# A change to a kernel

A Trainium2 kernel in raw Bass. Each change is traced through the code before it is run; then its result is given, and at the end why.

## The inputs

The reference program's inputs, by name, type and shape:

~~~text
x: float32 [5000, 128]
src: int32 [165000]
dst: int32 [165000]
edge_attr_100: float32 [165000, 100]
edge_weight: float32 [165000]
L0_gnn_mlp_w1: float32 [6, 100, 128]
L0_gnn_mlp_b1: float32 [6, 128]
L0_gnn_mlp_w2: float32 [6, 128, 128]
L0_gnn_mlp_b2: float32 [6, 128]
L0_gnn_conv_w1: float32 [6, 128, 128]
L0_gnn_conv_w2: float32 [6, 128, 128]
L0_gnn_conv_b2: float32 [6, 128]
L0_gnn_lin_w: float32 [6, 128, 128]
L0_gnn_lin_b: float32 [6, 128]
~~~

## The kernel

This version passes the check below. Parts that the changes do not touch are left out, as marked.

~~~python
from contextlib import ExitStack
import concourse.bass as bass
from concourse import mybir
ALU = mybir.AluOpType
ACT = mybir.ActivationFunctionType
AX = mybir.AxisListType
F32 = mybir.dt.float32
BF16 = mybir.dt.bfloat16
I32 = mybir.dt.int32
P = 128
TILE = 128
CHUNK_TILES = 8
HALF_TILES = 4
HALF = HALF_TILES * TILE
CHUNK = CHUNK_TILES * TILE
UNROLL = 6
SUM_BANKS = 3
SEGMENT_ROUNDS = 3
LAST_ROUNDS = 2
WINDOW = 128
BANK = 512
CUTOFF = 10.0
PI = 3.141592653589793
LOG2 = 0.6931471805599453
CLAMP = 30.0
EPS = 1e-5
PARTS = 3
W1, W2, CW1, CW2, LW, B1, CB2, LB, WEIGHT_COLS = 0, 128, 256, 384, 512, 640, 641, 642, 643
def gnn_resnorm(nc, x_t, x_rows, src_idx, dst_idx, edge_len, attr_t, weights, b2_rows, out):
    layers = weights.shape[0] - 1
    chunks, attrs, _ = attr_t.shape
    tiles = chunks * CHUNK_TILES
    nodes_pad = x_t.shape[1]
    nodes = out.shape[0]
    blocks = nodes_pad // P
    groups = nodes_pad // BANK
    rounds = chunks // UNROLL
    segments = groups - 2
    spare_rounds = rounds - segments * SEGMENT_ROUNDS - LAST_ROUNDS
    segment_chunks = SEGMENT_ROUNDS * UNROLL
    last_chunk = (rounds - LAST_ROUNDS) * UNROLL
    windows = nodes_pad // WINDOW
    halves = 2 * chunks
    steps = halves + 1
    lins = halves + 2
    assert rounds * UNROLL == chunks and spare_rounds >= 0 and layers % 2 == 0
    xf_rows = [nc.dram_tensor(f"xf_rows{p}", [nodes_pad, P], F32, kind="Internal").ap() for p in range(2)]
    with ExitStack() as ctx:
        def sb(name, shape, dt=F32):
            return ctx.enter_context(nc.sbuf_tensor(name, shape, dt))
        def sem(name):
            return ctx.enter_context(nc.semaphore(name))
        def bank(name):
            return ctx.enter_context(nc.psum_tensor(name, [P, BANK], F32))
        dst_sb = sb("dst_sb", [P, tiles], I32)
        dst_f = sb("dst_f", [P, tiles])
        dst_rel = sb("dst_rel", [P, tiles + CHUNK_TILES])
        cut = sb("cut", [P, tiles + CHUNK_TILES])
        cut_tmp = sb("cut_tmp", [P, tiles])
        angle = sb("angle", [P, tiles])
        h_t = sb("h_t", [P, nodes_pad])
        agg_t = sb("agg_t", [P, nodes_pad + WINDOW])
        xf_sb = sb("xf_sb", [P, nodes_pad])
        w_sb = [sb(f"w_sb{p}", [P, WEIGHT_COLS]) for p in range(2)]
# ... lines 65 to 68 left out
        b2_parts = sb("b2_parts", [P, layers + 1, P], BF16)
# ... lines 70 to 74 left out
        ones_row = sb("ones_row", [1, P])
        ones = sb("ones", [P, P], BF16)
# ... lines 77 to 83 left out
        xg = [sb(f"xg{u}", [P, CHUNK_TILES * P]) for u in range(UNROLL)]
        src_now = [sb(f"src_now{u}", [P, CHUNK_TILES], I32) for u in range(UNROLL)]
# ... lines 86 to 90 left out
        msg = [sb(f"msg{s}", [P, HALF]) for s in range(2)]
        dst_now = sb("dst_now", [P, CHUNK_TILES])
        n_cl = sb("n_cl", [P, BANK])
        n_e = sb("n_e", [P, BANK])
        n_l = sb("n_l", [P, BANK])
        n_ssp = sb("n_ssp", [P, BANK])
        h_now = sb("h_now", [P, BANK])
        mean = sb("mean", [P, blocks])
        var = sb("var", [P, blocks])
        std = sb("std", [P, blocks])
        rstd = sb("rstd", [P, blocks])
        p_lin = [bank(f"p_lin{s}") for s in range(2)]
        p_w = [bank(f"p_w{s}") for s in range(2)]
        p_agg = [bank(f"p_agg{u}") for u in range(SUM_BANKS)]
        p_node = bank("p_node")
        loads = sem("loads")
        consts = sem("consts")
        xt_loaded = sem("xt_loaded")
        xr_loaded = sem("xr_loaded")
        w_loaded = sem("w_loaded")
        attr_loaded = [sem(f"attr_loaded{u}") for u in range(UNROLL)]
        src_loaded = [sem(f"src_loaded{u}") for u in range(UNROLL)]
        gathered = [sem(f"gathered{u}") for u in range(UNROLL)]
        prep = sem("prep")
        sin_done = sem("sin_done")
        bases_spread = sem("bases_spread")
# ... lines 117 to 125 left out
        msg_done = sem("msg_done")
# ... lines 127 to 139 left out
        xf_product = sem("xf_product")
        xf_copied = sem("xf_copied")
        xf_stored = sem("xf_stored")
        h_rows = sem("h_rows")
        z_added = sem("z_added")
        z_summed = sem("z_summed")
        z_centred = sem("z_centred")
        z_squared = sem("z_squared")
        var_summed = sem("var_summed")
        var_ready = sem("var_ready")
        std_ready = sem("std_ready")
        rstd_ready = sem("rstd_ready")
        z_normed = sem("z_normed")
        out_done = sem("out_done")
        turns = {e: sem(f"turns_{e}") for e in ("pool", "act", "dve", "pe")}
        w1 = [w[0:attrs, W1:W1 + P] for w in w_sb]
        w2, cw1, cw2, lw = ([w[:, c:c + P] for w in w_sb] for c in (W2, CW1, CW2, LW))
        b1, cb2, lb = ([w[:, c:c + 1] for w in w_sb] for c in (B1, CB2, LB))
        xf_dram = [x.rearrange("(g j p) f -> g p j f", j=4, p=P) for x in xf_rows]
        LIN_FREE, MSG_FREE, ADD_FREE, H_FREE = 2 * UNROLL, 2 * UNROLL, SUM_BANKS, 1
        SSP_FREE = SCATTER_FREE = 2
        PREP_CONSTS, PREP_OFF = 11, 29
        def wait_alone(eng, name, semaphore, value):
            eng.wait_ge(semaphore, value)
            eng.sem_inc(turns[name], 1)
        def both_paths(eng, run):
            eng.wait_ge(flag_ready, 1)
            is_far = eng.value_load(far_flag[0:1, 0:1], min_val=0, max_val=1)
            with eng.If(is_far == 0):
                run(False)
            with eng.Else():
                run(True)
        def edge_rounds(eng, body, node_step, is_far, l):
            def run(first, count):
                with eng.Fori(0, count) as r:
                    for u in range(UNROLL):
                        body(first + r, u)
            with eng.Fori(0, segments) as k:
                run(k * SEGMENT_ROUNDS, SEGMENT_ROUNDS)
                if not is_far:
                    node_step(k, l * chunks + (k + 1) * segment_chunks)
            if is_far:
                run(segments * SEGMENT_ROUNDS, spare_rounds + LAST_ROUNDS)
                with eng.Fori(0, groups) as k:
                    node_step(k, (l + 1) * chunks)
            else:
                run(segments * SEGMENT_ROUNDS, spare_rounds)
                node_step(groups - 2, l * chunks + last_chunk)
                run(rounds - LAST_ROUNDS, LAST_ROUNDS)
                node_step(groups - 1, (l + 1) * chunks)
        def group_of(tile, k):
            return tile[:, bass.ds(k * BANK, BANK)]
        block = ctx.enter_context(nc.Block())
        @block.sync
        def _(sp):
            sp.dma_start(dst_sb[:, :], dst_idx).then_inc(loads, 16)
            sp.dma_start(cut_tmp[:, :], edge_len).then_inc(loads, 16)
            sp.dma_start(w_sb[0][:, :], weights[0]).then_inc(w_loaded, 16)
            sp.dma_start(b2_sb[:, :, :], b2_rows).then_inc(loads, 16)
            sp.dma_start(h_t[:, :], x_t).then_inc(xt_loaded, 16)
            def load_attr(u, c, reads):
                sp.wait_ge(lin_done, reads)
                sp.dma_start(attr_sb[u][0:attrs, :], attr_t[bass.ds(c, 1), :, :].rearrange("a p w -> (a p) w")
                             ).then_inc(attr_loaded[u], 16)
            with sp.Fori(0, layers) as l:
                with sp.Fori(0, rounds) as i:
                    for u in range(UNROLL):
                        c = i * UNROLL + u
                        sp.wait_ge(msg_done, l * halves + 2 * c + 2)
                        sp.dma_start(src_now[u][:, :], src_idx[bass.ds(c, 1), :, :].rearrange("a p t -> (a p) t")
                                     ).then_inc(src_loaded[u], 16)
                        load_attr(u, c, l * lins + 2 * c + 2)
            load_attr(0, 0, layers * lins + 2)
            sp.wait_ge(agg_zeroed, groups * (layers + 1))
            sp.dma_start(agg_t[:, 0:nodes_pad], x_rows.rearrange("p b f -> p (b f)")).then_inc(xr_loaded, 16)
            for g in range(groups):
                sp.wait_ge(z_normed, g + 1)
                rows = min(nodes - g * BANK, BANK)
                whole = rows // P
                z = xf_sb[:, g * BANK:(g + 1) * BANK].rearrange("p (j f) -> p j f", f=P)
                sp.dma_start(out[g * BANK:g * BANK + whole * P, :].rearrange("(j p) f -> p j f", p=P),
                             z[:, 0:whole, :]).then_inc(out_done, 16)
                if rows % P:
                    sp.dma_start(out[g * BANK + whole * P:nodes, :],
                                 z[0:rows % P, whole, :]).then_inc(out_done, 16)
            sp.wait_ge(out_done, 16 * (groups + (1 if nodes % P else 0)))
        @block.gpsimd
        def _(pool):
            nc.gpsimd.iota(node_no[:, :], [[1, WINDOW]], base=0, channel_multiplier=0,
                           allow_small_or_imprecise_dtypes=True).then_inc(consts, 1)
            nc.gpsimd.iota(diag_no[:, :], [[1, P]], base=0, channel_multiplier=-1,
                           allow_small_or_imprecise_dtypes=True).then_inc(consts, 1)
            bound = segments * segment_chunks
            nc.gpsimd.iota(final_nodes[:, 0:bound], [[BANK, segments], [0, segment_chunks]], base=0,
                           channel_multiplier=0, allow_small_or_imprecise_dtypes=True).then_inc(consts, 1)
            nc.gpsimd.iota(final_nodes[:, bound:last_chunk], [[0, last_chunk - bound]], base=segments * BANK,
                           channel_multiplier=0, allow_small_or_imprecise_dtypes=True).then_inc(consts, 1)
            nc.gpsimd.iota(final_nodes[:, last_chunk:], [[0, chunks - last_chunk]], base=(segments + 1) * BANK,
                           channel_multiplier=0, allow_small_or_imprecise_dtypes=True).then_inc(consts, 1)
            with pool.Fori(0, layers // 2) as m:
                for p in range(2):
                    l = 2 * m + p
                    wait_alone(pool, "pool", xf_stored, 16 * groups * (l + 1))
                    with pool.Fori(0, rounds) as i:
                        for u in range(UNROLL):
                            pool.wait_ge(msg_done, l * halves + 2 * (i * UNROLL + u) + 2)
                            wait_alone(pool, "pool", src_loaded[u], 16 * (l * rounds + i + 1))
                            for t in range(CHUNK_TILES):
                                nc.gpsimd.indirect_dma_start(
                                    out=xg[u][:, t * P:(t + 1) * P], out_offset=None, in_=xf_rows[p],
                                    in_offset=bass.IndirectOffsetOnAxis(ap=src_now[u][:, t:t + 1], axis=0),
                                ).then_inc(gathered[u], 16)
        @block.scalar
        def _(act):
            act.wait_ge(prep, 2)
            nc.scalar.activation(angle[:, :], cut[:, 0:tiles], ACT.Sin, bias=half_pi[:, :],
                                 scale=-PI / (2 * CUTOFF)).then_inc(sin_done, 1)
            nc.scalar.preload_act_table_set("natural_log_exp_and_others")
            for g in range(groups):
                act.wait_ge(xf_product, g + 1)
                nc.scalar.copy(xf_sb[:, g * BANK:(g + 1) * BANK], p_lin[g % 2][:, :]).then_inc(xf_copied, 1)
                act.wait_ge(xf_copied, g + 1)
                act.dma_start(xf_dram[0][g], xf_sb[:, g * BANK:(g + 1) * BANK].rearrange("p (j f) -> p j f", f=P)
                              ).then_inc(xf_stored, 16)
            def layers_of(is_far):
                with act.Fori(0, layers // 2) as m:
                    for p in range(2):
                        l = 2 * m + p
                        act.dma_start(w_sb[1 - p][:, :], weights[bass.ds(l + 1, 1), :, :].rearrange("a p w -> (a p) w")
                                      ).then_inc(w_loaded, 16)
                        def exp_ln(s, no):
                            act.wait_ge(clamp_done, no)
                            nc.scalar.activation(e_x[s][:, :], x_cl[s][:, :], ACT.Exp).then_inc(exp_done, 1)
                            act.wait_ge(exp_done, no)
                            nc.scalar.activation(l_x[s][:, :], e_x[s][:, :], ACT.Ln, bias=half_col[:, :],
                                                 scale=0.5).then_inc(ln_done, 1)
                        def body(i, u):
                            q = 2 * (i * UNROLL + u)
                            exp_ln(1, l * steps + q + 2)
                            exp_ln(0, l * steps + q + 3)
                        def node_step(k, _):
                            n = l * groups + k + 1
                            act.wait_ge(node_clamp, n)
                            nc.scalar.activation(n_e[:, :], n_cl[:, :], ACT.Exp).then_inc(node_exp, 1)
                            act.wait_ge(node_exp, n)
                            nc.scalar.activation(n_l[:, :], n_e[:, :], ACT.Ln, bias=half_col[:, :],
                                                 scale=0.5).then_inc(node_ln, 1)
                            act.wait_ge(h_done, n)
                            nc.scalar.copy(group_of(h_t, k), h_now[:, :]).then_inc(h_kept, 1)
                            act.wait_ge(xf_product, groups + n)
                            nc.scalar.copy(group_of(xf_sb, k), p_node[:, :]).then_inc(xf_copied, 1)
                            act.wait_ge(xf_copied, groups + n)
                            act.dma_start(xf_dram[1 - p][bass.ds(k, 1)].rearrange("a p j f -> p (a j) f"),
                                          group_of(xf_sb, k).rearrange("p (j f) -> p j f", f=P)
                                          ).then_inc(xf_stored, 16)
                        exp_ln(0, l * steps + 1)
                        edge_rounds(act, body, node_step, is_far, l)
            both_paths(act, layers_of)
            act.wait_ge(var_ready, 1)
            nc.scalar.activation(std[:, :], var[:, :], ACT.Sqrt).then_inc(std_ready, 1)
        @block.vector
        def _(dve):
            step = [0]
            def stepped(ins):
                step[0] += 1
                ins.then_inc(prep, 1)
                dve.wait_ge(prep, step[0])
            dve.sem_inc(lin_done, LIN_FREE)
            dve.sem_inc(ssp_done, SSP_FREE)
            dve.sem_inc(msg_done, MSG_FREE)
            dve.sem_inc(scattered, SCATTER_FREE)
            dve.sem_inc(agg_added, ADD_FREE)
            dve.sem_inc(h_kept, H_FREE)
            dve.wait_ge(loads, 48)
            stepped(nc.vector.memset(half_pi[:, :], PI / 2))
            stepped(nc.vector.tensor_scalar(cut[:, 0:tiles], cut_tmp[:, :], 0.0, CUTOFF, ALU.max, ALU.min))
            stepped(nc.vector.memset(cut[:, tiles:], 0.0))
            stepped(nc.vector.memset(dst_rel[:, tiles:], 0.0))
            stepped(nc.vector.memset(half_col[:, :], 0.5))
            stepped(nc.vector.memset(ones_row[:, :], 1.0))
            stepped(nc.vector.memset(zeros[:, :], 0.0))
            stepped(nc.vector.memset(agg_t[:, :], 0.0))
            dve.sem_inc(agg_zeroed, groups)
            stepped(nc.vector.tensor_copy(dst_f[:, :], dst_sb[:, :]))
            dve.wait_ge(consts, 5)
            stepped(nc.vector.tensor_scalar(ident[:, :], diag_no[:, :], 0.0, None, ALU.is_equal))
            stepped(nc.vector.memset(ones[:, :], 1.0))
            assert step[0] == PREP_CONSTS
            stepped(nc.vector.memset(b2_parts[:, :, :], 0.0))
            for i in range(PARTS):
                stepped(nc.vector.tensor_copy(b2_cut[:, :, :], b2_sb[:, :, :]))
                stepped(nc.vector.scalar_tensor_tensor(
                    out=b2_parts[:, :, :], in0=b2_cut[:, :, :], scalar=ident[:, i:i + 1], in1=b2_parts[:, :, :],
                    op0=ALU.mult, op1=ALU.add))
                if i < PARTS - 1:
# ... lines 335 to 340 left out
            stepped(nc.vector.tensor_tensor(cut[:, 0:tiles], cut[:, 0:tiles], angle[:, :], ALU.mult))
            dve.wait_ge(bases_spread, 1)
            stepped(nc.vector.tensor_tensor(
                dst_rel[:, 0:tiles].rearrange("p (c t) -> p c t", t=CHUNK_TILES),
# ... lines 345 to 355 left out
            stepped(nc.vector.tensor_reduce(far_parts[:, 1:2], early[:, :], AX.X, ALU.max))
            nc.vector.tensor_reduce(far_flag[:, :], far_parts[:, :], AX.X, ALU.max).then_inc(flag_ready, 1)
            def layers_of(is_far):
                with dve.Fori(0, layers // 2) as m:
                    for p in range(2):
                        l = 2 * m + p
                        def clamp(s, q):
                            dve.wait_ge(lin_done, l * lins + q + 1 + LIN_FREE)
                            nc.vector.tensor_scalar(x_cl[s][:, :], p_lin[s][:, :], b1[p], CLAMP,
                                                    ALU.add, ALU.min).then_inc(clamp_done, 1)
                        def make_ssp(s, no):
                            dve.wait_ge(ln_done, no)
                            nc.vector.scalar_tensor_tensor(
                                out=ssp[s][:, :], in0=p_lin[s][:, :], scalar=b1m[p][:, :], in1=l_x[s][:, :],
                                op0=ALU.add, op1=ALU.max).then_inc(ssp_done, 1)
                        def hot_rows(s, tile, rel_ap, at, some=range(HALF_TILES)):
                            for t in some:
                                ins = nc.vector.tensor_scalar(
                                    onehot[s][:, t, :], node_no[:, :], rel_ap(at + t),
                                    cut[:, bass.ds(tile + t, 1)], ALU.is_equal, ALU.mult)
                            if HALF_TILES - 1 in some:
                                ins.then_inc(hot_done, 1)
                        def near_hot(s, q, some=range(HALF_TILES)):
                            if 0 in some:
                                dve.wait_ge(scattered, l * halves + q - 1 + SCATTER_FREE)
                            hot_rows(s, q * HALF_TILES, lambda t: dst_rel[:, bass.ds(t, 1)], q * HALF_TILES, some)
                        def body(i, u):
                            c = i * UNROLL + u
                            no = l * chunks + c
                            for s in range(2):
                                q = 2 * c + s
                                clamp(1 - s, q + 1)
                                if not is_far:
                                    near_hot(1 - s, q + 1, range(HALF_TILES // 2))
                                dve.wait_ge(w_done, l * halves + q + 1)
                                if s == 0:
                                    dve.wait_ge(gathered[u], 16 * CHUNK_TILES * (l * rounds + i + 1))
                                nc.vector.tensor_tensor(msg[s][:, :], p_w[s][:, :], xg[u][:, s * HALF:(s + 1) * HALF],
                                                        ALU.mult).then_inc(msg_done, 1)
                                if not is_far:
                                    near_hot(1 - s, q + 1, range(HALF_TILES // 2, HALF_TILES))
                                make_ssp(1 - s, l * steps + q + 2)
                            if not is_far:
                                base = dve.value_load(dst_sb[0:1, bass.ds(c * CHUNK_TILES, 1)],
                                                      min_val=0, max_val=nodes - 1)
                                dve.wait_ge(scattered, l * halves + 2 * c + 2 + SCATTER_FREE)
                                add(u, base, no + 1)
                                return
                            nc.vector.tensor_copy(dst_now[:, :], dst_f[:, bass.ds(c * CHUNK_TILES, CHUNK_TILES)]
                                                  ).then_inc(shift_done, 1)
                            wait_alone(dve, "dve", shift_done, no * (windows + 1) + 1)
                            with dve.Fori(0, windows) as w:
                                n = no * windows + w
                                for s in range(2):
                                    hot_rows(s, c * CHUNK_TILES + s * HALF_TILES,
                                             lambda t: dst_now[:, t:t + 1], s * HALF_TILES)
                                dve.wait_ge(hot_done, 2 * n + 2)
                                nc.vector.tensor_scalar(dst_now[:, :], dst_now[:, :], float(WINDOW), None,
                                                        ALU.subtract).then_inc(shift_done, 1)
                                dve.wait_ge(shift_done, no * (windows + 1) + w + 2)
                                dve.wait_ge(scattered, 2 * n + 2 + SCATTER_FREE)
                                add(u, w * WINDOW, n + 1)
                        def add(u, at, n):
                            now = agg_t[:, bass.ds(at, WINDOW)]
                            nc.vector.tensor_tensor(now, p_agg[u % SUM_BANKS][:, 0:WINDOW], now, ALU.add).then_inc(agg_added, 1)
                            wait_alone(dve, "dve", agg_added, n + ADD_FREE)
                        def node_step(k, _):
                            n = l * groups + k + 1
                            dve.wait_ge(node_lin, n)
                            nc.vector.tensor_scalar(n_cl[:, :], p_node[:, :], cb2[p], CLAMP,
                                                    ALU.add, ALU.min).then_inc(node_clamp, 1)
                            nc.vector.tensor_copy(group_of(agg_t, k), zeros[:, :]).then_inc(agg_zeroed, 1)
                            dve.wait_ge(node_ln, n)
                            nc.vector.scalar_tensor_tensor(
                                out=n_ssp[:, :], in0=p_node[:, :], scalar=cb2m[p][:, :], in1=n_l[:, :],
                                op0=ALU.add, op1=ALU.max).then_inc(node_ssp, 1)
                            dve.wait_ge(h_kept, n - 1 + H_FREE)
                            dve.wait_ge(node_out, n)
                            nc.vector.scalar_tensor_tensor(
                                out=h_now[:, :], in0=p_node[:, :], scalar=lb[p], in1=group_of(h_t, k),
                                op0=ALU.add, op1=ALU.add).then_inc(h_done, 1)
                            wait_alone(dve, "dve", agg_zeroed, groups + n)
                        dve.wait_ge(w_loaded, 16 * (l + 1))
                        nc.vector.tensor_scalar(b1m[p][:, :], b1[p], LOG2, None, ALU.subtract).then_inc(bias_ready, 1)
                        nc.vector.tensor_scalar(cb2m[p][:, :], cb2[p], LOG2, None, ALU.subtract).then_inc(bias_ready, 1)
                        dve.wait_ge(bias_ready, 2 * (l + 1))
                        clamp(0, 0)
                        make_ssp(0, l * steps + 1)
                        if not is_far:
                            near_hot(0, 0)
                        edge_rounds(dve, body, node_step, is_far, l)
            both_paths(dve, layers_of)
            dve.wait_ge(xr_loaded, 16)
            dve.wait_ge(xf_stored, 16 * groups * (layers + 1))
            shape = [P, 4, P]
            for g in range(groups):
                z = xf_sb[:, g * BANK:(g + 1) * BANK].rearrange("p (j f) -> p j f", f=P)
                cols = slice(4 * g, 4 * g + 4)
                x_rows_now = agg_t[:, g * BANK:(g + 1) * BANK].rearrange("p (j f) -> p j f", f=P)
                squares = msg[g % 2][:, :].rearrange("p (j f) -> p j f", f=P)
                dve.wait_ge(h_rows, g + 1)
                nc.vector.tensor_tensor(z, p_w[g % 2][:, :].rearrange("p (j f) -> p j f", f=P), x_rows_now,
                                        ALU.add).then_inc(z_added, 1)
                dve.wait_ge(z_added, g + 1)
                nc.vector.tensor_reduce(mean[:, cols], z, AX.X, ALU.add).then_inc(z_summed, 1)
                dve.wait_ge(z_summed, g + 1)
                nc.vector.scalar_tensor_tensor(
                    out=z, in0=mean[:, cols].unsqueeze(2).to_broadcast(shape), scalar=-1.0 / P, in1=z,
                    op0=ALU.mult, op1=ALU.add).then_inc(z_centred, 1)
                dve.wait_ge(z_centred, g + 1)
                nc.vector.tensor_tensor(squares, z, z, ALU.mult).then_inc(z_squared, 1)
                dve.wait_ge(z_squared, g + 1)
                nc.vector.tensor_reduce(var[:, cols], squares, AX.X, ALU.add).then_inc(var_summed, 1)
            dve.wait_ge(var_summed, groups)
            nc.vector.tensor_scalar(var[:, :], var[:, :], 1.0 / P, EPS, ALU.mult, ALU.add).then_inc(var_ready, 1)
            dve.wait_ge(std_ready, 1)
            nc.vector.reciprocal(rstd[:, :], std[:, :]).then_inc(rstd_ready, 1)
            dve.wait_ge(rstd_ready, 1)
            for g in range(groups):
                z = xf_sb[:, g * BANK:(g + 1) * BANK].rearrange("p (j f) -> p j f", f=P)
                nc.vector.tensor_tensor(z, z, rstd[:, 4 * g:4 * g + 4].unsqueeze(2).to_broadcast(shape),
                                        ALU.mult).then_inc(z_normed, 1)
        @block.tensor
        def _(pe):
            pe.wait_ge(prep, PREP_CONSTS)
            nc.tensor.matmul(p_agg[0][:, 0:chunks], ones_row[:, :], dst_f[0:1, 0:tiles:CHUNK_TILES],
                             start=True, stop=True).then_inc(bases_spread, 1)
            pe.wait_ge(w_loaded, 16)
            pe.wait_ge(xt_loaded, 16)
            for g in range(groups):
                if g >= 2:
                    pe.wait_ge(xf_copied, g - 1)
                for j in range(4):
                    b = 4 * g + j
                    mm = nc.tensor.matmul(p_lin[g % 2][:, j * P:(j + 1) * P], h_t[:, b * P:(b + 1) * P], cw1[0],
                                          start=True, stop=True)
                mm.then_inc(xf_product, 1)
            pe.wait_ge(xf_copied, groups)
            pe.wait_ge(prep, PREP_OFF)
            nc.tensor.transpose(p_agg[1][0:1, 0:P], off[:, :], ident[:, :]).then_inc(off_turned, 1)
            def layers_of(is_far):
                with pe.Fori(0, layers // 2) as m:
                    for p in range(2):
                        l = 2 * m + p
                        def lin(u, s, q):
                            pe.wait_ge(ssp_done, l * steps + q - 1 + SSP_FREE)
                            nc.tensor.matmul(p_lin[s][:, :], w1[p], attr_sb[u][0:attrs, s * HALF:(s + 1) * HALF],
                                             start=True, stop=True).then_inc(lin_done, 1)
                        def bias(s, messages):
                            pe.wait_ge(msg_done, messages + MSG_FREE)
                            nc.tensor.matmul(p_w[s][:, :].rearrange("p (j f) -> p j f", f=P), ones[:, :],
                                             b2_parts[:, bass.ds(l, 1), :].to_broadcast([P, HALF_TILES, P]),
                                             start=True, stop=False, skip_group_check=True)
                        def scatter(u, s, start, stop):
                            for t in range(HALF_TILES):
                                mm = nc.tensor.matmul(p_agg[u % SUM_BANKS][:, 0:WINDOW], msg[s][:, t * TILE:(t + 1) * TILE],
                                                      onehot[s][:, t, :], start=(start and t == 0),
                                                      stop=(stop and t == HALF_TILES - 1))
                            mm.then_inc(scattered, 1)
                        def body(i, u):
                            c = i * UNROLL + u
                            no = l * chunks + c
                            for s in range(2):
                                q = 2 * c + s
                                pe.wait_ge(ssp_done, l * steps + q + 1 + SSP_FREE)
                                for t in range(HALF_TILES):
                                    cols = slice(t * TILE, (t + 1) * TILE)
                                    mm = nc.tensor.matmul(p_w[s][:, cols], ssp[s][:, cols], w2[p], start=False,
                                                          stop=(t == HALF_TILES - 1), skip_group_check=True)
                                mm.then_inc(w_done, 1)
                                nxt = (u + 1) % UNROLL
                                if s == 0:
                                    pe.wait_ge(attr_loaded[nxt], 16 * (l * rounds + i + 1 + (nxt == 0)))
                                lin(nxt, s, q + 2)
                                bias(1 - s, l * halves + q)
                                if is_far:
                                    continue
                                if s == 0:
                                    pe.wait_ge(agg_added, no + 1)
                                pe.wait_ge(hot_done, l * steps + q + 1)
                                pe.wait_ge(msg_done, l * halves + q + 1 + MSG_FREE)
                                scatter(u, s, s == 0, s == 1)
                            if is_far:
                                wait_alone(pe, "pe", msg_done, l * halves + 2 * c + 2 + MSG_FREE)
                                with pe.Fori(0, windows) as w:
                                    n = no * windows + w
                                    pe.wait_ge(agg_added, n + ADD_FREE)
                                    for s in range(2):
                                        pe.wait_ge(hot_done, 2 * n + s + 1)
                                        scatter(u, s, s == 0, s == 1)
                        def node_step(k, chunks_before):
                            n = l * groups + k + 1
                            pe.wait_ge(agg_added, chunks_before * (windows if is_far else 1) + ADD_FREE)
                            pe.wait_ge(xf_copied, groups + n - 1)
                            nc.tensor.matmul(p_node[:, :], cw2[p], group_of(agg_t, k),
                                             start=True, stop=True).then_inc(node_lin, 1)
                            pe.wait_ge(node_ssp, n)
                            nc.tensor.matmul(p_node[:, :], lw[p], n_ssp[:, :],
                                             start=True, stop=True).then_inc(node_out, 1)
                            pe.wait_ge(w_loaded, 16 * (l + 2))
                            pe.wait_ge(h_done, n)
                            for j in range(4):
                                mm = nc.tensor.matmul(p_node[:, j * P:(j + 1) * P], h_now[:, j * P:(j + 1) * P],
                                                      cw1[1 - p], start=True, stop=True)
                            mm.then_inc(xf_product, 1)
# ... lines 561 to 569 left out
            for g in range(groups):
                if g >= 2:
                    pe.wait_ge(z_added, g - 1)
                for j in range(4):
                    b = 4 * g + j
                    mm = nc.tensor.transpose(p_w[g % 2][:, j * P:(j + 1) * P], h_t[:, b * P:(b + 1) * P], ident[:, :])
                mm.then_inc(h_rows, 1)
def kernel(x, src, dst, edge_attr_100, edge_weight, L0_gnn_mlp_w1, L0_gnn_mlp_b1, L0_gnn_mlp_w2, L0_gnn_mlp_b2,
# ... lines 578 to 583 left out
    edges = np.asarray(src).shape[0]
    layers, attrs, _ = np.asarray(L0_gnn_mlp_w1).shape
# ... lines 586 to 588 left out
    def by_tile(a, fill):
        a = np.asarray(a)
        return np.ascontiguousarray(np.pad(a, (0, edges_pad - edges), constant_values=fill).reshape(-1, P).T)
    x_pad = np.pad(x, ((0, nodes_pad - nodes), (0, 0)))
    attr = np.pad(np.asarray(edge_attr_100), ((0, edges_pad - edges), (0, 0)))
    weights = np.zeros((layers + 1, P, WEIGHT_COLS), np.float32)
# ... lines 595 to 602 left out
    arrays = {
        "x_t": np.ascontiguousarray(x_pad.T),
        "x_rows": np.ascontiguousarray(x_pad.reshape(-1, P, P).transpose(1, 0, 2)),
        "src_idx": np.ascontiguousarray(by_tile(src, 0).reshape(P, -1, CHUNK_TILES).transpose(1, 0, 2)),
        "dst_idx": by_tile(dst, nodes - 1),
        "edge_len": by_tile(edge_weight, 2 * CUTOFF),
        "attr_t": np.ascontiguousarray(attr.reshape(-1, CHUNK, attrs).transpose(0, 2, 1)),
        "weights": weights,
        "b2_rows": np.ascontiguousarray(np.pad(np.tile(np.asarray(L0_gnn_mlp_b2)[None], (PARTS, 1, 1)),
                                               ((0, P - PARTS), (0, 1), (0, 0)))),
    }
    nc = bacc.Bacc("TRN2", target_bir_lowering=False, num_devices=1)
    args = [nc.dram_tensor(n, a.shape, mybir.dt.from_np(a.dtype), kind="ExternalInput").ap() for n, a in arrays.items()]
    out = nc.dram_tensor("out", (nodes, width), F32, kind="ExternalOutput").ap()
    gnn_resnorm(nc, *args, out)
    r = run_bass_kernel_spmd(nc, [arrays], core_ids=[0])
    return r.results[0]["out"]
~~~

## The check

Each version is built for the chip and then run in the instruction-level simulator with its race detector on. The run must end, and the outputs must be finite and agree with the reference within bounds. A version can fail by a data race, a semaphore race, a deadlock, NaN or inf, wrong values, a read of memory that it has not written, or a refusal by the build. The simulator fills memory that was never written with NaN and refuses most reads of bytes that still belong to an earlier tile. The race detector takes semaphore waits and drains, with what follows from them, as order. Queue order serves between TensorE's matmuls and transposes, except in the row-tile case below; on another engine it does not order a compute instruction's write after an earlier compute instruction's read, whatever the distance. It also counts as data races, when nothing orders them, two engines on one PSUM bank and 32-partition quadrant, reads included; two matmuls from different row tiles of one tiling mode into one bank and quadrant; and two Pool instructions in which different Q7 cores both read or both write the same 16 partitions, the cores being counted from each operand's start partition. A wait on an engine's compute instruction covers its earlier compute instructions. Most reads of SBUF or PSUM bytes last written under another tensor's name are refused, padding included.

## Change 1, to the kernel above

~~~diff
--- before.py
+++ after.py
@@ -19,6 +19,7 @@
 LAST_ROUNDS = 2
 WINDOW = 128
 BANK = 512
+XT_GROUPS = 2
 CUTOFF = 10.0
 PI = 3.141592653589793
 LOG2 = 0.6931471805599453
@@ -26,7 +27,7 @@
 EPS = 1e-5
 PARTS = 3
 W1, W2, CW1, CW2, LW, B1, CB2, LB, WEIGHT_COLS = 0, 128, 256, 384, 512, 640, 641, 642, 643
-def gnn_resnorm(nc, x_t, x_rows, src_idx, dst_idx, edge_len, attr_t, weights, b2_rows, out):
+def gnn_resnorm(nc, edges, x_t, x_rows, src_idx, dst_idx, edge_len, attr_t, weights, b2_rows, out):
     layers = weights.shape[0] - 1
     chunks, attrs, _ = attr_t.shape
     tiles = chunks * CHUNK_TILES
@@ -43,7 +44,8 @@
     halves = 2 * chunks
     steps = halves + 1
     lins = halves + 2
-    assert rounds * UNROLL == chunks and spare_rounds >= 0 and layers % 2 == 0
+    pad_tiles = tiles - -(-edges // TILE)
+    assert rounds * UNROLL == chunks and spare_rounds >= 0 and pad_tiles < CHUNK_TILES and layers % 2 == 0
     xf_rows = [nc.dram_tensor(f"xf_rows{p}", [nodes_pad, P], F32, kind="Internal").ap() for p in range(2)]
     with ExitStack() as ctx:
         def sb(name, shape, dt=F32):
@@ -95,17 +97,19 @@
         n_l = sb("n_l", [P, BANK])
         n_ssp = sb("n_ssp", [P, BANK])
         h_now = sb("h_now", [P, BANK])
-        mean = sb("mean", [P, blocks])
+        sums = sb("sums", [P, blocks, 6])
+        mean_var = sb("mean_var", [P, blocks, 2])
         var = sb("var", [P, blocks])
         std = sb("std", [P, blocks])
         rstd = sb("rstd", [P, blocks])
+        shift = sb("shift", [P, blocks])
         p_lin = [bank(f"p_lin{s}") for s in range(2)]
         p_w = [bank(f"p_w{s}") for s in range(2)]
         p_agg = [bank(f"p_agg{u}") for u in range(SUM_BANKS)]
         p_node = bank("p_node")
         loads = sem("loads")
         consts = sem("consts")
-        xt_loaded = sem("xt_loaded")
+        xt_loaded = [sem(f"xt_loaded{i}") for i in range(-(-groups // XT_GROUPS))]
         xr_loaded = sem("xr_loaded")
         w_loaded = sem("w_loaded")
         attr_loaded = [sem(f"attr_loaded{u}") for u in range(UNROLL)]
@@ -143,13 +147,12 @@
         h_rows = sem("h_rows")
         z_added = sem("z_added")
         z_summed = sem("z_summed")
-        z_centred = sem("z_centred")
-        z_squared = sem("z_squared")
-        var_summed = sem("var_summed")
+        var_known = sem("var_known")
         var_ready = sem("var_ready")
         std_ready = sem("std_ready")
         rstd_ready = sem("rstd_ready")
-        z_normed = sem("z_normed")
+        shift_ready = sem("shift_ready")
+        z_normed = [sem(f"z_normed{i}") for i in range(2)]
         out_done = sem("out_done")
         turns = {e: sem(f"turns_{e}") for e in ("pool", "act", "dve", "pe")}
         w1 = [w[0:attrs, W1:W1 + P] for w in w_sb]
@@ -158,7 +161,7 @@
         xf_dram = [x.rearrange("(g j p) f -> g p j f", j=4, p=P) for x in xf_rows]
         LIN_FREE, MSG_FREE, ADD_FREE, H_FREE = 2 * UNROLL, 2 * UNROLL, SUM_BANKS, 1
         SSP_FREE = SCATTER_FREE = 2
-        PREP_CONSTS, PREP_OFF = 11, 29
+        PREP_CLIPPED, PREP_CONSTS, PREP_OFF = 11, 12, 29
         def wait_alone(eng, name, semaphore, value):
             eng.wait_ge(semaphore, value)
             eng.sem_inc(turns[name], 1)
@@ -174,29 +177,36 @@
                 with eng.Fori(0, count) as r:
                     for u in range(UNROLL):
                         body(first + r, u)
+            def run_last():
+                for u in range(UNROLL):
+                    body(rounds - 1, u)
             with eng.Fori(0, segments) as k:
                 run(k * SEGMENT_ROUNDS, SEGMENT_ROUNDS)
                 if not is_far:
                     node_step(k, l * chunks + (k + 1) * segment_chunks)
             if is_far:
-                run(segments * SEGMENT_ROUNDS, spare_rounds + LAST_ROUNDS)
+                run(segments * SEGMENT_ROUNDS, spare_rounds + LAST_ROUNDS - 1)
+                run_last()
                 with eng.Fori(0, groups) as k:
                     node_step(k, (l + 1) * chunks)
             else:
                 run(segments * SEGMENT_ROUNDS, spare_rounds)
                 node_step(groups - 2, l * chunks + last_chunk)
-                run(rounds - LAST_ROUNDS, LAST_ROUNDS)
+                run(rounds - LAST_ROUNDS, LAST_ROUNDS - 1)
+                run_last()
                 node_step(groups - 1, (l + 1) * chunks)
         def group_of(tile, k):
             return tile[:, bass.ds(k * BANK, BANK)]
         block = ctx.enter_context(nc.Block())
         @block.sync
         def _(sp):
+            sp.dma_start(w_sb[0][:, :], weights[0]).then_inc(w_loaded, 16)
+            for g in range(0, groups, XT_GROUPS):
+                cols = slice(g * BANK, min(g + XT_GROUPS, groups) * BANK)
+                sp.dma_start(h_t[:, cols], x_t[:, cols]).then_inc(xt_loaded[g // XT_GROUPS], 16)
             sp.dma_start(dst_sb[:, :], dst_idx).then_inc(loads, 16)
             sp.dma_start(cut_tmp[:, :], edge_len).then_inc(loads, 16)
-            sp.dma_start(w_sb[0][:, :], weights[0]).then_inc(w_loaded, 16)
             sp.dma_start(b2_sb[:, :, :], b2_rows).then_inc(loads, 16)
-            sp.dma_start(h_t[:, :], x_t).then_inc(xt_loaded, 16)
             def load_attr(u, c, reads):
                 sp.wait_ge(lin_done, reads)
                 sp.dma_start(attr_sb[u][0:attrs, :], attr_t[bass.ds(c, 1), :, :].rearrange("a p w -> (a p) w")
@@ -213,7 +223,7 @@
             sp.wait_ge(agg_zeroed, groups * (layers + 1))
             sp.dma_start(agg_t[:, 0:nodes_pad], x_rows.rearrange("p b f -> p (b f)")).then_inc(xr_loaded, 16)
             for g in range(groups):
-                sp.wait_ge(z_normed, g + 1)
+                sp.wait_ge(z_normed[g % 2], g // 2 + 1)
                 rows = min(nodes - g * BANK, BANK)
                 whole = rows // P
                 z = xf_sb[:, g * BANK:(g + 1) * BANK].rearrange("p (j f) -> p j f", f=P)
@@ -240,18 +250,23 @@
                 for p in range(2):
                     l = 2 * m + p
                     wait_alone(pool, "pool", xf_stored, 16 * groups * (l + 1))
-                    with pool.Fori(0, rounds) as i:
+                    def gather(i, u, pads):
+                        pool.wait_ge(msg_done, l * halves + 2 * (i * UNROLL + u) + 2)
+                        wait_alone(pool, "pool", src_loaded[u], 16 * (l * rounds + i + 1))
+                        for t in range(CHUNK_TILES - pads):
+                            nc.gpsimd.indirect_dma_start(
+                                out=xg[u][:, t * P:(t + 1) * P], out_offset=None, in_=xf_rows[p],
+                                in_offset=bass.IndirectOffsetOnAxis(ap=src_now[u][:, t:t + 1], axis=0),
+                            ).then_inc(gathered[u], 16)
+                    with pool.Fori(0, rounds - 1) as i:
                         for u in range(UNROLL):
-                            pool.wait_ge(msg_done, l * halves + 2 * (i * UNROLL + u) + 2)
-                            wait_alone(pool, "pool", src_loaded[u], 16 * (l * rounds + i + 1))
-                            for t in range(CHUNK_TILES):
-                                nc.gpsimd.indirect_dma_start(
-                                    out=xg[u][:, t * P:(t + 1) * P], out_offset=None, in_=xf_rows[p],
-                                    in_offset=bass.IndirectOffsetOnAxis(ap=src_now[u][:, t:t + 1], axis=0),
-                                ).then_inc(gathered[u], 16)
+                            gather(i, u, 0)
+                    for u in range(UNROLL - 1):
+                        gather(rounds - 1, u, 0)
+                    gather(rounds - 1, UNROLL - 1, pad_tiles)
         @block.scalar
         def _(act):
-            act.wait_ge(prep, 2)
+            act.wait_ge(prep, PREP_CLIPPED)
             nc.scalar.activation(angle[:, :], cut[:, 0:tiles], ACT.Sin, bias=half_pi[:, :],
                                  scale=-PI / (2 * CUTOFF)).then_inc(sin_done, 1)
             nc.scalar.preload_act_table_set("natural_log_exp_and_others")
@@ -297,6 +312,12 @@
             both_paths(act, layers_of)
             act.wait_ge(var_ready, 1)
             nc.scalar.activation(std[:, :], var[:, :], ACT.Sqrt).then_inc(std_ready, 1)
+            act.wait_ge(shift_ready, 1)
+            for g in range(1, groups, 2):
+                for b in range(4 * g, 4 * g + 4):
+                    z = xf_sb[:, b * P:(b + 1) * P]
+                    ins = nc.scalar.activation(z, z, ACT.Identity, bias=shift[:, b:b + 1], scale=rstd[:, b:b + 1])
+                ins.then_inc(z_normed[1], 1)
         @block.vector
         def _(dve):
             step = [0]
@@ -310,9 +331,7 @@
             dve.sem_inc(scattered, SCATTER_FREE)
             dve.sem_inc(agg_added, ADD_FREE)
             dve.sem_inc(h_kept, H_FREE)
-            dve.wait_ge(loads, 48)
             stepped(nc.vector.memset(half_pi[:, :], PI / 2))
-            stepped(nc.vector.tensor_scalar(cut[:, 0:tiles], cut_tmp[:, :], 0.0, CUTOFF, ALU.max, ALU.min))
             stepped(nc.vector.memset(cut[:, tiles:], 0.0))
             stepped(nc.vector.memset(dst_rel[:, tiles:], 0.0))
             stepped(nc.vector.memset(half_col[:, :], 0.5))
@@ -320,12 +339,15 @@
             stepped(nc.vector.memset(zeros[:, :], 0.0))
             stepped(nc.vector.memset(agg_t[:, :], 0.0))
             dve.sem_inc(agg_zeroed, groups)
-            stepped(nc.vector.tensor_copy(dst_f[:, :], dst_sb[:, :]))
+            stepped(nc.vector.memset(ones[:, :], 1.0))
+            stepped(nc.vector.memset(b2_parts[:, :, :], 0.0))
             dve.wait_ge(consts, 5)
             stepped(nc.vector.tensor_scalar(ident[:, :], diag_no[:, :], 0.0, None, ALU.is_equal))
-            stepped(nc.vector.memset(ones[:, :], 1.0))
+            dve.wait_ge(loads, 48)
+            stepped(nc.vector.tensor_scalar(cut[:, 0:tiles], cut_tmp[:, :], 0.0, CUTOFF, ALU.max, ALU.min))
+            assert step[0] == PREP_CLIPPED
+            stepped(nc.vector.tensor_copy(dst_f[:, :], dst_sb[:, :]))
             assert step[0] == PREP_CONSTS
-            stepped(nc.vector.memset(b2_parts[:, :, :], 0.0))
             for i in range(PARTS):
                 stepped(nc.vector.tensor_copy(b2_cut[:, :, :], b2_sb[:, :, :]))
                 stepped(nc.vector.scalar_tensor_tensor(
@@ -379,6 +401,12 @@
                             if 0 in some:
                                 dve.wait_ge(scattered, l * halves + q - 1 + SCATTER_FREE)
                             hot_rows(s, q * HALF_TILES, lambda t: dst_rel[:, bass.ds(t, 1)], q * HALF_TILES, some)
+                        def gathers(i, u):
+                            count = 16 * CHUNK_TILES * (l * rounds + i + 1)
+                            if u < UNROLL - 1:
+                                return count
+                            is_last = isinstance(i, int) and i == rounds - 1
+                            return count - 16 * pad_tiles * (l + 1 if is_last else l)
                         def body(i, u):
                             c = i * UNROLL + u
                             no = l * chunks + c
@@ -389,7 +417,7 @@
                                     near_hot(1 - s, q + 1, range(HALF_TILES // 2))
                                 dve.wait_ge(w_done, l * halves + q + 1)
                                 if s == 0:
-                                    dve.wait_ge(gathered[u], 16 * CHUNK_TILES * (l * rounds + i + 1))
+                                    dve.wait_ge(gathered[u], gathers(i, u))
                                 nc.vector.tensor_tensor(msg[s][:, :], p_w[s][:, :], xg[u][:, s * HALF:(s + 1) * HALF],
                                                         ALU.mult).then_inc(msg_done, 1)
                                 if not is_far:
@@ -447,42 +475,35 @@
             both_paths(dve, layers_of)
             dve.wait_ge(xr_loaded, 16)
             dve.wait_ge(xf_stored, 16 * groups * (layers + 1))
-            shape = [P, 4, P]
             for g in range(groups):
-                z = xf_sb[:, g * BANK:(g + 1) * BANK].rearrange("p (j f) -> p j f", f=P)
-                cols = slice(4 * g, 4 * g + 4)
-                x_rows_now = agg_t[:, g * BANK:(g + 1) * BANK].rearrange("p (j f) -> p j f", f=P)
-                squares = msg[g % 2][:, :].rearrange("p (j f) -> p j f", f=P)
                 dve.wait_ge(h_rows, g + 1)
-                nc.vector.tensor_tensor(z, p_w[g % 2][:, :].rearrange("p (j f) -> p j f", f=P), x_rows_now,
-                                        ALU.add).then_inc(z_added, 1)
+                nc.vector.tensor_tensor(xf_sb[:, g * BANK:(g + 1) * BANK], p_w[g % 2][:, :],
+                                        agg_t[:, g * BANK:(g + 1) * BANK], ALU.add).then_inc(z_added, 1)
                 dve.wait_ge(z_added, g + 1)
-                nc.vector.tensor_reduce(mean[:, cols], z, AX.X, ALU.add).then_inc(z_summed, 1)
-                dve.wait_ge(z_summed, g + 1)
-                nc.vector.scalar_tensor_tensor(
-                    out=z, in0=mean[:, cols].unsqueeze(2).to_broadcast(shape), scalar=-1.0 / P, in1=z,
-                    op0=ALU.mult, op1=ALU.add).then_inc(z_centred, 1)
-                dve.wait_ge(z_centred, g + 1)
-                nc.vector.tensor_tensor(squares, z, z, ALU.mult).then_inc(z_squared, 1)
-                dve.wait_ge(z_squared, g + 1)
-                nc.vector.tensor_reduce(var[:, cols], squares, AX.X, ALU.add).then_inc(var_summed, 1)
-            dve.wait_ge(var_summed, groups)
-            nc.vector.tensor_scalar(var[:, :], var[:, :], 1.0 / P, EPS, ALU.mult, ALU.add).then_inc(var_ready, 1)
+                for b in range(4 * g, 4 * g + 4):
+                    nc.vector.bn_stats(sums[:, b, :], xf_sb[:, b * P:(b + 1) * P]).then_inc(z_summed, 1)
+                dve.wait_ge(z_summed, 4 * g + 4)
+                for b in range(4 * g, 4 * g + 4):
+                    nc.vector.bn_aggr(mean_var[:, b, :], sums[:, b, :]).then_inc(var_known, 1)
+            dve.wait_ge(var_known, blocks)
+            nc.vector.tensor_scalar(var[:, :], mean_var[:, :, 1], EPS, None, ALU.add).then_inc(var_ready, 1)
             dve.wait_ge(std_ready, 1)
             nc.vector.reciprocal(rstd[:, :], std[:, :]).then_inc(rstd_ready, 1)
             dve.wait_ge(rstd_ready, 1)
-            for g in range(groups):
-                z = xf_sb[:, g * BANK:(g + 1) * BANK].rearrange("p (j f) -> p j f", f=P)
-                nc.vector.tensor_tensor(z, z, rstd[:, 4 * g:4 * g + 4].unsqueeze(2).to_broadcast(shape),
-                                        ALU.mult).then_inc(z_normed, 1)
+            nc.vector.scalar_tensor_tensor(out=shift[:, :], in0=mean_var[:, :, 0], scalar=-1.0, in1=rstd[:, :],
+                                           op0=ALU.mult, op1=ALU.mult).then_inc(shift_ready, 1)
+            for g in range(0, groups, 2):
+                for b in range(4 * g, 4 * g + 4):
+                    z = xf_sb[:, b * P:(b + 1) * P]
+                    ins = nc.vector.tensor_scalar(z, z, mean_var[:, b, 0:1], rstd[:, b:b + 1],
+                                                  ALU.subtract, ALU.mult)
+                ins.then_inc(z_normed[0], 1)
         @block.tensor
         def _(pe):
-            pe.wait_ge(prep, PREP_CONSTS)
-            nc.tensor.matmul(p_agg[0][:, 0:chunks], ones_row[:, :], dst_f[0:1, 0:tiles:CHUNK_TILES],
-                             start=True, stop=True).then_inc(bases_spread, 1)
             pe.wait_ge(w_loaded, 16)
-            pe.wait_ge(xt_loaded, 16)
             for g in range(groups):
+                if g % XT_GROUPS == 0:
+                    pe.wait_ge(xt_loaded[g // XT_GROUPS], 16)
                 if g >= 2:
                     pe.wait_ge(xf_copied, g - 1)
                 for j in range(4):
@@ -490,6 +511,9 @@
                     mm = nc.tensor.matmul(p_lin[g % 2][:, j * P:(j + 1) * P], h_t[:, b * P:(b + 1) * P], cw1[0],
                                           start=True, stop=True)
                 mm.then_inc(xf_product, 1)
+            pe.wait_ge(prep, PREP_CONSTS)
+            nc.tensor.matmul(p_agg[0][:, 0:chunks], ones_row[:, :], dst_f[0:1, 0:tiles:CHUNK_TILES],
+                             start=True, stop=True).then_inc(bases_spread, 1)
             pe.wait_ge(xf_copied, groups)
             pe.wait_ge(prep, PREP_OFF)
             nc.tensor.transpose(p_agg[1][0:1, 0:P], off[:, :], ident[:, :]).then_inc(off_turned, 1)
@@ -614,6 +638,6 @@
     nc = bacc.Bacc("TRN2", target_bir_lowering=False, num_devices=1)
     args = [nc.dram_tensor(n, a.shape, mybir.dt.from_np(a.dtype), kind="ExternalInput").ap() for n, a in arrays.items()]
     out = nc.dram_tensor("out", (nodes, width), F32, kind="ExternalOutput").ap()
-    gnn_resnorm(nc, *args, out)
+    gnn_resnorm(nc, edges, *args, out)
     r = run_bass_kernel_spmd(nc, [arrays], core_ids=[0])
     return r.results[0]["out"]
~~~

### Trace

1. Hunks in the diff's order.
 - `XT_GROUPS = 2`, and a new parameter `edges`.
 - `pad_tiles` and an assert that it is below 8.
 - Buffers: `mean` removed; `sums`, `mean_var`, `shift` added. `xt_loaded` becomes a list.
 - Semaphores `z_centred`, `z_squared`, `var_summed` removed; `var_known`, `shift_ready` added; `z_normed` becomes a pair.
 - `PREP_CLIPPED = 11`, `PREP_CONSTS = 12`.
 - `edge_rounds` peels the last round with a Python integer.
 - SP: weights first, `h_t` in slices, output waits per parity.
 - Pool: the last chunk gathers `8 - pad_tiles` tiles into `xg[5]`.
 - ACT: Sin waits for 11; odd groups are normalized on ACT.
 - DVE: prep reordered; wait value `gathers`; tail through `bn_stats` and `bn_aggr`.
 - PE: node products before the `bases_spread` matmul.
 - Host passes `edges`.

2. Prep numbering. New order: half_pi 1, cut tail 2, dst_rel tail 3, half_col 4, ones_row 5, zeros 6, agg_t 7, ones 8, b2_parts 9, ident 10, clip 11, dst_f 12. Both asserts hold. The old order also had 12 steps before the `PARTS` loop (11, then b2_parts), so `PREP_OFF` = 29 keeps its meaning. `b2_sb`, `dst_sb` and `cut_tmp` are read only after `wait_ge(loads, 48)`; ident is read from `diag_no` after `consts` 5. Sin reads half_pi (1) and cut (11) after `prep` 11. The matmul reads ones_row (5) and dst_f (12) after `prep` 12.

3. Can the startup deadlock? PE at g=2 needs `xf_copied` 1 from ACT, which first needs `prep` 11. DVE reaches 12 on `loads` and `consts` only, from SP and Pool. PE then finishes its products and issues the bases matmul, and DVE's `wait_ge(bases_spread, 1)` is met. ACT does Sin before any `xf_product` wait, so nothing PE produces stands before it. No cycle in the printed lines; 335-340 and 345-355 are left out.

4. Does the moved matmul meet another access to `p_agg[0]`? The products use `p_lin`; the off transpose uses `p_agg[1]`, a different bank. DVE reads the bases after `bases_spread`. The first scatter into `p_agg[0]` is inside `layers_of` and waits `hot_done`, which DVE produces later than that read. Ordered.

5. `h_t` slices. g=0 waits `xt_loaded[0]`, g=2 waits `xt_loaded[1]`, and an odd final group is covered by `min(g + XT_GROUPS, groups)`. One DMA increments each semaphore, so 16 means all of it landed, as the Trainium skill's DMA page asks. DVE reads `h_t` in node_step after `node_out`, and ACT writes it after `h_done`; both follow PE instructions behind all slice waits. `w_loaded`: ACT's next weight DMA comes after `xf_product`, hence after PE saw 16, so the first 16 cannot be mixed with the second.

6. Peeled rounds. Near: segments×3, spare, node_step, one round starting at rounds-2, then rounds-1: the same total. Far: spare + 1 looped rounds, then rounds-1: the same. With integer `i`, last q = halves-1, and `near_hot(0, halves)` starts at tile 4·halves = tiles, inside the `tiles + CHUNK_TILES` columns of `cut` and `dst_rel`. PE's last `attr_loaded[0]` wait is 16·((l+1)·rounds+1), met by the next layer's load or by `load_attr(0, 0, ...)`. `value_load` and `bass.ds` take a constant start here. Node-step arguments do not change.

7. Gather counts. Take rounds = R, pads = p. Layer 0, u=5, round 0: Pool adds 128, DVE waits 128. Middle i: 128(i+1) on both sides. Last: Pool total is 128R-16p; DVE, with `is_last` true and l=0, waits 128R-16p. Layer 1 round 0: 128(R+1)-16p on both sides. Last of layer 1: 256R-32p, equal to the `l + 1` term. Could a looped index be an int equal to R-1? Loops stop at R-2, so no. For u<5 counts are full.
 Could two batches on `gathered[5]` mix? Pool waits `msg_done` 2c+2 with 12 preloaded, that is both halves of chunk c-6, which stand behind DVE's exact wait. Closed.

8. What does msg read in the skipped tiles of `xg[5]`? Round R-2 wrote all eight tiles under the same name and DVE waited for that; `rounds >= segments * 3 + 2` gives at least two rounds. The data are finite. Padding edges have length 20 clipped to 10, so `cut` comes from sin near 0 and the one-hot rows are about zero. Before, those rows gathered node 0 with the same factor. The next layer overwrites them after `msg_done`. The skipped tiles are the final `pad_tiles`, holding only padding, by `tiles - ceil(edges/128)`, and the assert keeps them inside the last chunk. The assert needs the real edge count; lines 586-588 are left out, so its truth is not printed.

9. Tail statistics. `z_added` g+1 is waited before `bn_stats`; blocks = 4·groups, and `z_summed` 4g+4 is waited before `bn_aggr`; `var_known` = blocks before var. Each same-engine read after write has its wait, which the Trainium skill's VectorE page requires. `sums` gets 6 values per block and `mean_var` 2; each is fully written before reading. `bn_stats` sees 128 fp32 values. The mean of squared deviations equals the old sum/128, then EPS is added. The Trainium skill does not give the output layout; mean at 0 and variance at 1 is what the code takes. The removed waits went with centring and squares, whose accesses are gone; `msg` is no longer touched here. PE's transpose into `p_w[g % 2]` still waits `z_added` g-1, the sole reader of that bank.

10. Normalization. DVE even: (z-mean)·rstd. ACT odd: z·rstd + shift, shift = -mean·rstd; the ScalarE page's func(scale·in+bias) with [P,1] operands. Same result. Does ACT write z while DVE still reads it? `shift_ready` follows DVE waits on all `z_summed`, so every `bn_stats` read is complete, and `rstd_ready` was waited before shift. DVE's in-place writes follow the same waits. The groups are disjoint. The earlier ACT stores of `xf_sb` are behind DVE's `xf_stored` wait.
 The table for Identity: the skill says filler functions are in every set and the back end places loads.

11. SP waits: g=0→[0]≥1, g=1→[1]≥1, g=2→[0]≥2, g=3→[1]≥2. Each semaphore has one producing engine in order, incremented on the fourth block, whose completion covers the earlier three. `out_done` does not change.

12. Space: net growth is 24+8+4-4 = 32 bytes per block per partition, small; the total cannot be formed. Semaphores grow by about groups/2.

13. Weighing. No race, miscount or cycle was found. The riskiest new access is the read of `xg[5]`'s skipped tiles, closed by the full gather of round R-2 and the exact value in `gathers`. The remaining doubts are the `pad_tiles` assert, an expression minus an expression as a wait value, and the `bn_stats` operand forms. The forecast is a pass.

Verdict before the run: it passes the check (chance of passing: 84 in 100).

### Result

The version was refused by the build.

~~~text
negative_wait: it waits on a semaphore against a negative constant, or a register that may be negative, for which a chip waits for ever: leave such a wait out: ['DVE_tmp_10166', 'DVE_tmp_11079', 'DVE_tmp_11623', 'DVE_tmp_3712', 'DVE_tmp_4153', 'DVE_tmp_4516', 'DVE_tmp_4858', 'DVE_tmp_5775', 'DVE_tmp_6214', 'DVE_tmp_6575', 'DVE_tmp_6917', 'DVE_tmp_7796', 'DVE
loaded_wait: it waits on a semaphore against a value that is loaded from memory and that nothing bounds; a chip waits for ever on a negative one: load it with value_load(min_val=, max_val=), which asserts them, or wait against max(value, 0): ['DVE_tmp_10166', 'DVE_tmp_11079', 'DVE_tmp_11623', 'DVE_tmp_3712', 'DVE_tmp_4153', 'DVE_tmp_4516', 'DVE_tmp_4858', 'DVE_tmp_5775', 'DVE_tmp_6214', 'DVE_tmp_6575', 'DVE_tmp_6917', 'DVE_tmp_7796', 'DVE
~~~

## Trying a fix

Both lines of the message name the same kind of DVE register: a wait value that may be negative and that nothing bounds. Both lists are cut. The change's `return count - 16 * pad_tiles * (l + 1 if is_last else l)` subtracts one register expression from another. Its value is positive, as step 7 recounts, but the difference as written does not show it; step 13 names this only as a doubt. The line is built for `u = 5` at four places per parity near and three far, 14 in all; 12 names are visible. A repair can give the same counts without that subtraction. With `whole = 16 * (CHUNK_TILES * rounds - pad_tiles)`, a positive Python integer, they are `whole * l + 128 * (i + 1)` and, at the end, `whole * (l + 1)`. No other printed wait subtracts a register expression.

~~~diff
--- before.py
+++ after.py
@@ -407,5 +407,8 @@
                                 return count
                             is_last = isinstance(i, int) and i == rounds - 1
-                            return count - 16 * pad_tiles * (l + 1 if is_last else l)
+                            whole = 16 * (CHUNK_TILES * rounds - pad_tiles)
+                            if is_last:
+                                return whole * (l + 1)
+                            return whole * l + 16 * CHUNK_TILES * (i + 1)
                         def body(i, u):
                             c = i * UNROLL + u
~~~

Every register term in the wait now has a positive integer coefficient, as in the accepted `l * halves + q + 1` waits, and the counts equal Pool's: `128 * (i + 1)` in layer 0, `whole` at its end, `2 * whole` after layer 1. No buffer, semaphore or instruction order changes. The build refusal may have hidden a later fault in `bn_stats`, the ACT normalization or the left-out lines; a pass remains likely. Chance of passing: 87 in 100.

The patched version passed the check.

The run confirms that the build accepts the collected form and that the version passes the check; it was not run on a chip. The patch only quiets the check: the counts are those asked for before, which were never negative, and the waits do the same, now with no register term subtracted. It adds no order, gives up no overlap and keeps the skipped gathers. The step from `DVE_tmp` names to 14 places remains a reading of the code.

## Why change 1 failed

The rule comes from the message: the build must see from the form of a wait value that it cannot be negative. Correct values are not enough. `l = 2 * m + p` and the looped `i` are built from loop registers, so `gathers` loads nothing from memory, although the second line speaks of a loaded value. How the check forms its bound is not printed. The patch changes only the form of the value in `gathers`, and with no register term subtracted the refusal is gone. Before the change the wait was `16 * CHUNK_TILES * (l * rounds + i + 1)`, a sum of non-negative terms, which protected it.

On a chip. The build refuses this version, so no program exists and nothing reaches a chip.

The trace in hindsight. Step 7 computed the counts correctly and closed on their equality with Pool's, but never asked in what form the wait value reaches the builder. Step 13 named "an expression minus an expression as a wait value" as a doubt and left it unresolved. The printed code offered the contrast: register waits such as `l * halves + q - 1 + SCATTER_FREE` subtract constants only, and preloads such as `SCATTER_FREE` keep them from going below zero.

To carry over. When a change subtracts a register term in a semaphore wait value, check, besides the equality of its values with the increments, that its form shows it non-negative: collect the terms so that no register term is subtracted, or bound the value, for which the message names `max(value, 0)` and, for a loaded value, `value_load(min_val=, max_val=)`.
